# A change to a kernel

A Trainium2 kernel in raw Bass. Each change is traced through the code before it is run; then its result is given, and at the end why.

## The inputs

From the reference program:

~~~python
kernel_name = 'mk_dlrm_tower_d1_rec_r8_974bc6'
~~~

The reference program's inputs, by name, type and shape:

~~~text
dense_ctx: float32 [1024, 16]
ids: int32 [1024, 32]
tbl_0: float32 [125000, 64]
tbl_1: float32 [1000, 64]
tbl_2: float32 [1250, 64]
tbl_3: float32 [1000, 64]
tbl_4: float32 [1250, 64]
tbl_5: float32 [12500, 64]
tbl_6: float32 [1250, 64]
tbl_7: float32 [12500, 64]
tbl_8: float32 [1250, 64]
tbl_9: float32 [1000, 64]
tbl_10: float32 [1000, 64]
tbl_11: float32 [1000, 64]
tbl_12: float32 [1250, 64]
tbl_13: float32 [1250, 64]
tbl_14: float32 [125000, 64]
tbl_15: float32 [125000, 64]
tbl_16: float32 [12500, 64]
tbl_17: float32 [1000, 64]
tbl_18: float32 [12500, 64]
tbl_19: float32 [1000, 64]
tbl_20: float32 [1000, 64]
tbl_21: float32 [1000, 64]
tbl_22: float32 [1000, 64]
tbl_23: float32 [12500, 64]
tbl_24: float32 [12500, 64]
tbl_25: float32 [12500, 64]
tbl_26: float32 [1250, 64]
tbl_27: float32 [1250, 64]
tbl_28: float32 [1000, 64]
tbl_29: float32 [1250, 64]
tbl_30: float32 [1000, 64]
tbl_31: float32 [1250, 64]
W_top1: float32 [544, 512]
b_top1: float32 [512]
W_top2: float32 [512, 256]
b_top2: float32 [256]
W_top3: float32 [256, 1]
L0_rec_kernels: float32 [496, 64, 64]
~~~

## The kernel

This version passes the check below.

~~~python
from contextlib import ExitStack
import concourse.bass as bass
from concourse import mybir
SAMPLES, FEATURES, DIM = 1024, 32, 64
PAIRS = FEATURES * (FEATURES - 1) // 2
DENSE = 16
HIN, H1, H2 = FEATURES + PAIRS + DENSE, 512, 256
ROWS = 128
TILES = SAMPLES // ROWS
GF = 4
GROUPS = FEATURES // GF
GCOLS = GF * DIM
BANK = 512
BANK_PAIRS = BANK // DIM
UNIT_PAIRS = 16
UNIT_COLS = UNIT_PAIRS * DIM
Y_SLOTS = 3
T_SLOTS = 3
XT_SLOTS = 4
XT_AHEAD = 3
BLOCKS = 2
CHUNK_PAIRS = 16
CHUNK_COLS = CHUNK_PAIRS * DIM
CHUNKS = PAIRS // CHUNK_PAIRS
K_SLOTS = 3
KB = -(-HIN // 128)
KLAST = HIN - (KB - 1) * 128
ACT_SHARE = 0.33
EXTRAS = 5
def first_pair(i):
    return i * (FEATURES - 1) - i * (i - 1) // 2
def plan_units():
    steps = []
    for r in range(GROUPS):
        g = GROUPS - 1 - r
        rows = [i for i in range(GF * g + GF - 1, GF * g - 1, -1) if i < FEATURES - 1]
        units, small = [], []
        def close():
            if small:
                p0 = first_pair(small[-1])
                units.append((p0, sum(FEATURES - 1 - i for i in small),
                              [(i, i + 1, FEATURES - 1 - i, first_pair(i) - p0) for i in reversed(small)]))
                small.clear()
        for i in rows:
            n = FEATURES - 1 - i
            if sum(FEATURES - 1 - k for k in small) + n > UNIT_PAIRS:
                close()
            if n <= UNIT_PAIRS:
                small.append(i)
            else:
                half = (n + 1) // 2
                units.append((first_pair(i), half, [(i, i + 1, half, 0)]))
                units.append((first_pair(i) + half, n - half, [(i, i + 1 + half, n - half, 0)]))
        close()
        steps.append(units)
    return steps
STEPS = plan_units()
UNITS = [(r, unit) for r, step in enumerate(STEPS) for unit in step]
UPT = len(UNITS)
assert UPT % Y_SLOTS == 0 and UPT % T_SLOTS == 0
FIRST_UNIT = [sum(len(s) for s in STEPS[:r]) for r in range(GROUPS)]
ACT_PAIRS = [round(unit[1] * ACT_SHARE) for _, unit in UNITS]
ACT_SUMS = [sum(1 for a in ACT_PAIRS[:u + 1] if a) for u in range(UPT)]
APT = ACT_SUMS[-1]
CHUNK_OF = [(PAIRS - 1 - unit[0]) // CHUNK_PAIRS for _, unit in UNITS]
def tower_kernel(nc, dense_ctx, ids, tables, W1, b1, W2, b2, W3, K, out):
    f32, f32r, i32 = mybir.dt.float32, mybir.dt.float32r, mybir.dt.int32
    ALU = mybir.AluOpType
    ACT = mybir.ActivationFunctionType
    X_AXIS = mybir.AxisListType.X
    ids_v = ids.rearrange("(t p) f -> t p f", p=ROWS)
    dense_v = dense_ctx.rearrange("(t p) c -> t p c", p=ROWS)
    out_v = out.rearrange("(m k p) o -> m p (k o)", k=2, p=ROWS)
    ctx = ExitStack()
    with ctx:
        def sb(name, shape, dt):
            return ctx.enter_context(nc.sbuf_tensor(name, shape, dt))
        def ps(name, cols):
            return ctx.enter_context(nc.psum_tensor(name, [128, cols], f32))
        def sem(name):
            return ctx.enter_context(nc.semaphore(name))
        k_split = sb("k_split", [128, PAIRS * DIM], f32r)
        x = sb("x", [128, 2, FEATURES * DIM], f32)
        x_hi = sb("x_hi", [128, BLOCKS, GF, 2, DIM], f32r)
        x_lo = sb("x_lo", [128, BLOCKS, GF, 2, DIM], f32r)
        xt_hi = sb("xt_hi", [128, XT_SLOTS, GF, ROWS], f32r)
        xt_lo = sb("xt_lo", [128, XT_SLOTS, GF, ROWS], f32r)
        prod = sb("prod", [128, T_SLOTS, UNIT_COLS], f32)
        h_in = sb("h_in", [128, 2, HIN], f32)
        scratch = sb("scratch", [128, K_SLOTS * CHUNK_COLS], f32)
        hin_t = scratch[:, 0:KB * 256].rearrange("p (k b) -> p k b", k=KB)
        h1_t = scratch[:, KB * 256:KB * 256 + 4 * 256].rearrange("p (k b) -> p k b", k=4)
        h2_t = scratch[:, KB * 256 + 4 * 256:KB * 256 + 6 * 256].rearrange("p (k b) -> p k b", k=2)
        w1 = sb("w1", [128, KB, H1], f32)
        w2 = sb("w2", [128, H1 // 128, H2], f32)
        w3 = sb("w3", [128, H2 // 128], f32)
        bias1 = sb("bias1", [128, H1 // 128], f32)
        bias2 = sb("bias2", [128, H2 // 128], f32)
        ids_sb = sb("ids_sb", [128, 2, FEATURES], i32)
        ident = sb("ident", [128, 128], f32)
        ident_r = sb("ident_r", [128, 128], f32r)
        y_out = sb("y_out", [128, 2], f32)
        y = [ps(f"y{n}", UNIT_COLS) for n in range(Y_SLOTS)]
        aux_a, aux_b = ps("aux_a", BANK), ps("aux_b", BANK)
        ident_made = sem("ident_made")
        ident_ready = sem("ident_ready")
        k_in = [sem(f"k_in{n}") for n in range(K_SLOTS)]
        k_hi_done = sem("k_hi_done")
        k_ready = sem("k_ready")
        weights_in = sem("weights_in")
        ids_in = [sem(f"ids_in{n}") for n in range(2)]
        gathered = [[sem(f"gathered{k}_{r}") for r in range(GROUPS)] for k in range(2)]
        x_hi_done = sem("x_hi_done")
        x_lo_done = sem("x_lo_done")
        xt_filled = sem("xt_filled")
        xt_ready = sem("xt_ready")
        y_ready = sem("y_ready")
        prod_done = sem("prod_done")
        dve_summed = sem("dve_summed")
        act_summed = sem("act_summed")
        z_done = sem("z_done")
        dense_in = [sem(f"dense_in{n}") for n in range(2)]
        mlp_filled = sem("mlp_filled")
        mlp_drained = sem("mlp_drained")
        out_done = sem("out_done")
        block = ctx.enter_context(nc.Block())
        def wait(eng, semaphore, value):
            if not isinstance(value, int) or value > 0:
                eng.wait_ge(semaphore, value)
        def turned_of(m, half):
            return m * EXTRAS + 1 + half
        def layer(m, n):
            return m * EXTRAS + 2 + n
        def twice(cols):
            return cols.rearrange("b (f k d) -> b f k d", f=GF, k=1).to_broadcast([128, GF, 2, DIM])
        def pairs_of_tiles(eng, body):
            body(0, True, False)
            with eng.Fori(1, TILES // 2 - 1) as m:
                body(m, False, False)
            body(TILES // 2 - 1, False, True)
        @block.sync
        def _(sp):
            for c in range(CHUNKS):
                if c >= K_SLOTS:
                    sp.wait_ge(k_ready, c - K_SLOTS + 1)
                p0 = PAIRS - (c + 1) * CHUNK_PAIRS
                src = K[p0:p0 + CHUNK_PAIRS].rearrange("p d e -> d p e")
                s = c % K_SLOTS
                for lane in (0, DIM):
                    dst = scratch[lane:lane + DIM, s * CHUNK_COLS:(s + 1) * CHUNK_COLS]
                    sp.dma_start(dst.rearrange("d (p e) -> d p e", e=DIM), src).then_inc(k_in[s], 16)
            full = (KB - 1) * 128
            sp.dma_start(w1[:, 0:KB - 1, :], W1[0:full].rearrange("(k p) n -> p k n", p=128)).then_inc(weights_in, 16)
            sp.dma_start(w1[0:KLAST, KB - 1, :], W1[full:HIN]).then_inc(weights_in, 16)
            sp.dma_start(w2[:, :, :], W2.rearrange("(k p) n -> p k n", p=128)).then_inc(weights_in, 16)
            sp.dma_start(w3[:, :], W3.rearrange("(k p) o -> p (k o)", p=128), allow_slow_non_contiguous=True).then_inc(weights_in, 16)
            sp.dma_start(bias1[:, :], b1.rearrange("(k p) -> p k", p=128), allow_slow_non_contiguous=True).then_inc(weights_in, 16)
            sp.dma_start(bias2[:, :], b2.rearrange("(k p) -> p k", p=128), allow_slow_non_contiguous=True).then_inc(weights_in, 16)
            def body(m, first, last):
                for k in range(2):
                    if not first:
                        sp.wait_ge(mlp_filled, turned_of(m - 1, k))
                    sp.dma_start(h_in[:, k, FEATURES + PAIRS:HIN], dense_v[2 * m + k]).then_inc(dense_in[k], 16)
                if not first:
                    store(m - 1)
            def store(m):
                sp.wait_ge(mlp_drained, layer(m, 3))
                sp.dma_start(out_v[m], y_out[:, :], allow_slow_non_contiguous=True).then_inc(out_done, 16)
            pairs_of_tiles(sp, body)
            store(TILES // 2 - 1)
            sp.wait_ge(out_done, 16 * (TILES // 2))
        @block.gpsimd
        def _(pool):
            nc.gpsimd.memset(ident[:, :], 0.0).then_inc(ident_made, 1)
            pool.wait_ge(ident_made, 1)
            nc.gpsimd.affine_select(out=ident[:, :], in_=ident[:, :], compare_op=ALU.not_equal, fill=1.0,
                                    base=0, pattern=[[-1, 128]], channel_multiplier=1).then_inc(ident_made, 1)
            def load_ids(t, k):
                pool.dma_start(ids_sb[:, k, :], ids_v[t]).then_inc(ids_in[k], 16)
            def gather(k, r):
                g = GROUPS - 1 - r
                for f in range(GF * g, GF * g + GF):
                    nc.gpsimd.indirect_dma_start(
                        x[:, k, f * DIM:(f + 1) * DIM], None, tables[f],
                        bass.IndirectOffsetOnAxis(ap=ids_sb[:, k, f:f + 1], axis=0)).then_inc(gathered[k][r], 16)
            def low_part(m, k, r):
                q = (2 * m + k) * GROUPS + r
                g = GROUPS - 1 - r
                wait(pool, gathered[k][r], (m + 1) * 16 * GF)
                wait(pool, x_hi_done, q + 1)
                wait(pool, xt_filled, q + 1 - BLOCKS)
                nc.gpsimd.tensor_tensor(x_lo[:, r % BLOCKS], twice(x[:, k, g * GCOLS:(g + 1) * GCOLS]),
                                        x_hi[:, r % BLOCKS].bitcast(f32), ALU.subtract).then_inc(x_lo_done, 1)
            def next_tile(m, k, m2, k2, more):
                if more:
                    load_ids(2 * m + k + 2, k)
                wait(pool, ids_in[k2], (m2 + 1) * 16)
                before = 2 * m2 + k2 - 1
                wait(pool, prod_done, (before) * UPT)
                wait(pool, z_done, before)
                pool.nop(nofuse=True)
                for r in range(GROUPS // 2):
                    gather(k2, r)
                low_part(m2, k2, 0)
                gather(k2, 4)
                low_part(m2, k2, 1)
                gather(k2, 5)
                low_part(m2, k2, 2)
                gather(k2, 6)
                gather(k2, 7)
                low_part(m2, k2, 3)
                for r in range(4, GROUPS):
                    low_part(m2, k2, r)
            load_ids(0, 0)
            load_ids(1, 1)
            pool.wait_ge(ids_in[0], 16)
            for r in range(GROUPS + 1):
                if r < GROUPS:
                    gather(0, r)
                if r:
                    low_part(0, 0, r - 1)
            def body(m, first, last):
                next_tile(m, 0, m, 1, not last)
                if not last:
                    next_tile(m, 1, m + 1, 0, True)
            pairs_of_tiles(pool, body)
        @block.tensor
        def _(pe):
            def transpose_x(m, k, r, behind_mlp):
                q = (2 * m + k) * GROUPS + r
                wait(pe, x_lo_done, q + 1)
                wait(pe, xt_ready, q)
                if behind_mlp is not None:
                    pe.wait_ge(mlp_drained, behind_mlp)
                for part, bank in ((x_hi, aux_a), (x_lo, aux_b)):
                    for f in range(GF):
                        rows = part[:, r % BLOCKS, f].rearrange("b k d -> b (k d)")
                        last = nc.tensor.matmul(bank[:, f * ROWS:(f + 1) * ROWS], rows, ident_r[:, :],
                                                start=True, stop=True)
                last.then_inc(xt_filled, 1)
            def units(m, k, r, first):
                t = 2 * m + k
                q = t * GROUPS + r
                wait(pe, xt_ready, q + 1)
                for n, (p0, pairs, segments) in enumerate(STEPS[r]):
                    u = FIRST_UNIT[r] + n
                    if first and k == 0:
                        pe.wait_ge(k_ready, CHUNK_OF[u] + 1)
                    wait(pe, prod_done, t * UPT + u + 1 - Y_SLOTS)
                    dst = y[u % Y_SLOTS]
                    for i, _, count, place in segments:
                        cuts = [place] + [c for c in (BANK_PAIRS,) if place < c < place + count] + [place + count]
                        for part in (xt_hi, xt_lo):
                            for a, b in zip(cuts, cuts[1:]):
                                last = nc.tensor.matmul(
                                    dst[:, a * DIM:b * DIM], part[:, r % XT_SLOTS, i % GF, :],
                                    k_split[:, (p0 + a) * DIM:(p0 + b) * DIM],
                                    start=part is xt_hi, stop=part is xt_lo)
                    last.then_inc(y_ready, 1)
            def transpose_h(m, k):
                t = 2 * m + k
                wait(pe, dve_summed, (t + 1) * UPT)
                wait(pe, act_summed, (t + 1) * APT)
                wait(pe, z_done, t + 1)
                wait(pe, dense_in[k], (m + 1) * 16)
                for b in range(KB - 1):
                    nc.tensor.transpose(aux_a[:, b * ROWS:(b + 1) * ROWS], h_in[:, k, b * 128:(b + 1) * 128], ident[:, :])
                nc.tensor.transpose(aux_b[0:KLAST, 0:ROWS], h_in[:, k, (KB - 1) * 128:HIN], ident[:, :])\
                    .then_inc(mlp_filled, 1)
            def layer1(m):
                pe.wait_ge(mlp_drained, turned_of(m, 1))
                for n in range(H1 // 128):
                    dst = (aux_a, aux_b)[n // 2][:, n % 2 * 256:n % 2 * 256 + 256]
                    for b in range(KB):
                        rows = 128 if b < KB - 1 else KLAST
                        last = nc.tensor.matmul(dst, w1[0:rows, b, n * 128:(n + 1) * 128], hin_t[0:rows, b, :],
                                                start=b == 0, stop=b == KB - 1)
                last.then_inc(mlp_filled, 1)
            def layer2(m):
                pe.wait_ge(mlp_drained, layer(m, 1))
                for n in range(H2 // 128):
                    for b in range(H1 // 128):
                        last = nc.tensor.matmul(aux_a[:, n * 256:(n + 1) * 256], w2[:, b, n * 128:(n + 1) * 128],
                                                h1_t[:, b, :], start=b == 0, stop=b == H1 // 128 - 1)
                last.then_inc(mlp_filled, 1)
            def layer3(m):
                pe.wait_ge(mlp_drained, layer(m, 2))
                for k in range(2):
                    for b in range(H2 // 128):
                        last = nc.tensor.matmul(aux_a[:, k:k + 1], h2_t[:, b, k * ROWS:(k + 1) * ROWS],
                                                w3[:, b:b + 1], start=b == 0, stop=b == H2 // 128 - 1)
                last.then_inc(mlp_filled, 1)
            def body(m, first, last):
                behind = None
                for s in range(2 * GROUPS):
                    k, r = divmod(s, GROUPS)
                    units(m, k, r, first)
                    a = s + XT_AHEAD
                    if a < 2 * GROUPS:
                        transpose_x(m, a // GROUPS, a % GROUPS, behind)
                        behind = None
                    elif not last:
                        transpose_x(m + 1, 0, a % GROUPS, behind)
                        behind = None
                    now = (2 * m + (s + XT_AHEAD) // GROUPS) * GROUPS + (s + XT_AHEAD) % GROUPS + 1
                    if k == 0 and r >= 4 and not first:
                        wait(pe, xt_ready, now)
                        if r == 4:
                            transpose_h(m - 1, 1)
                            behind = turned_of(m - 1, 1)
                        else:
                            (layer1, layer2, layer3)[r - 5](m - 1)
                            behind = layer(m - 1, r - 4)
                    if k == 1 and r == 4:
                        wait(pe, xt_ready, now)
                        transpose_h(m, 0)
                        behind = turned_of(m, 0)
            pe.wait_ge(ident_ready, 1)
            for r in range(XT_AHEAD):
                transpose_x(0, 0, r, None)
            pe.wait_ge(ident_made, 2)
            body(0, True, False)
            pe.wait_ge(weights_in, 6 * 16)
            with pe.Fori(1, TILES // 2 - 1) as m:
                body(m, False, False)
            body(TILES // 2 - 1, False, True)
            m = TILES // 2 - 1
            transpose_h(m, 1)
            layer1(m)
            layer2(m)
            layer3(m)
        @block.vector
        def _(dve):
            dve.wait_ge(ident_made, 2)
            nc.vector.tensor_copy(ident_r[:, :], ident[:, :]).then_inc(ident_ready, 1)
            split = [0]
            def split_k(upto):
                while split[0] <= min(upto, CHUNKS - 1):
                    c = split[0]
                    split[0] += 1
                    p0 = PAIRS - (c + 1) * CHUNK_PAIRS
                    cols = k_split[DIM:128, p0 * DIM:p0 * DIM + CHUNK_COLS]
                    s = c % K_SLOTS
                    dve.wait_ge(k_hi_done, c + 1)
                    nc.vector.tensor_tensor(cols, scratch[DIM:128, s * CHUNK_COLS:(s + 1) * CHUNK_COLS],
                                            cols.bitcast(f32), ALU.subtract).then_inc(k_ready, 1)
            def sum_unit(t, k, u):
                p0, pairs, _ = UNITS[u][1]
                mine = pairs - ACT_PAIRS[u]
                dve.wait_ge(prod_done, t * UPT + u + 1)
                nc.vector.tensor_reduce(
                    h_in[:, k, FEATURES + p0:FEATURES + p0 + mine],
                    prod[:, u % T_SLOTS, 0:mine * DIM].rearrange("b (p e) -> b p e", e=DIM),
                    X_AXIS, ALU.add).then_inc(dve_summed, 1)
            def body(m, first, last):
                for k in range(2):
                    t = 2 * m + k
                    if not first:
                        dve.wait_ge(mlp_filled, turned_of(m - 1, k))
                    for u, (r, (p0, pairs, segments)) in enumerate(UNITS):
                        if first and k == 0:
                            split_k(CHUNK_OF[min(u + 3, UPT - 1)])
                        if u == FIRST_UNIT[r]:
                            dve.wait_ge(gathered[k][r], (m + 1) * 16 * GF)
                        dve.wait_ge(y_ready, t * UPT + u + 1)
                        before = u - T_SLOTS
                        wait(dve, act_summed, t * APT + ACT_SUMS[before] if before >= 0
                             else (t - 1) * APT + ACT_SUMS[before + UPT])
                        wait(dve, dve_summed, t * UPT + before + 1)
                        for n, (i, j, count, place) in enumerate(segments):
                            cols = slice(place * DIM, (place + count) * DIM)
                            done = nc.vector.tensor_tensor(prod[:, u % T_SLOTS, cols], y[u % Y_SLOTS][:, cols],
                                                           x[:, k, j * DIM:(j + count) * DIM], ALU.mult)
                        done.then_inc(prod_done, 1)
                        if u:
                            sum_unit(t, k, u - 1)
                    nc.vector.tensor_reduce(h_in[:, k, 0:FEATURES], x[:, k, :].rearrange("b (f e) -> b f e", e=DIM),
                                            X_AXIS, ALU.add).then_inc(z_done, 1)
                    sum_unit(t, k, UPT - 1)
            pairs_of_tiles(dve, body)
        @block.scalar
        def _(act):
            split = [0]
            def split_k(upto):
                while split[0] <= min(upto, CHUNKS - 1):
                    c = split[0]
                    split[0] += 1
                    p0 = PAIRS - (c + 1) * CHUNK_PAIRS
                    s = c % K_SLOTS
                    act.wait_ge(k_in[s], (c // K_SLOTS + 1) * 32)
                    nc.scalar.activation(k_split[:, p0 * DIM:p0 * DIM + CHUNK_COLS],
                                         scratch[:, s * CHUNK_COLS:(s + 1) * CHUNK_COLS], ACT.Copy)\
                        .then_inc(k_hi_done, 1)
            def high_part(m, k, r):
                q = (2 * m + k) * GROUPS + r
                g = GROUPS - 1 - r
                wait(act, gathered[k][r], (m + 1) * 16 * GF)
                wait(act, xt_filled, q + 1 - BLOCKS)
                wait(act, x_lo_done, q + 1 - BLOCKS)
                nc.scalar.activation(x_hi[:, r % BLOCKS], twice(x[:, k, g * GCOLS:(g + 1) * GCOLS]), ACT.Copy)\
                    .then_inc(x_hi_done, 1)
            def keep_x(m, k, r, first):
                q = (2 * m + k) * GROUPS + r
                wait(act, xt_filled, q + 1)
                nc.scalar.activation(xt_hi[:, r % XT_SLOTS, :, :].rearrange("p f b -> p (f b)"), aux_a[:, :], ACT.Copy)
                nc.scalar.activation(xt_lo[:, r % XT_SLOTS, :, :].rearrange("p f b -> p (f b)"), aux_b[:, :], ACT.Copy)\
                    .then_inc(xt_ready, 1)
            def sum_units(m, k, r, first):
                t = 2 * m + k
                for n, (p0, pairs, _) in enumerate(STEPS[r]):
                    u = FIRST_UNIT[r] + n
                    if first and k == 0:
                        split_k(CHUNK_OF[min(u + 5, UPT - 1)])
                    if not ACT_PAIRS[u]:
                        continue
                    act.wait_ge(prod_done, t * UPT + u + 1)
                    for p in range(pairs - ACT_PAIRS[u], pairs):
                        cols = prod[:, u % T_SLOTS, p * DIM:(p + 1) * DIM]
                        done = nc.scalar.activation(cols, cols, ACT.Copy,
                                                    accum_out=h_in[:, k, FEATURES + p0 + p:FEATURES + p0 + p + 1])
                    done.then_inc(act_summed, 1)
            def keep_h(m, k):
                act.wait_ge(mlp_filled, turned_of(m, k))
                nc.scalar.activation(hin_t[:, 0:KB - 1, k * ROWS:(k + 1) * ROWS],
                                     aux_a[:, :].rearrange("p (b c) -> p b c", b=KB - 1), ACT.Copy)
                nc.scalar.activation(hin_t[0:KLAST, KB - 1, k * ROWS:(k + 1) * ROWS], aux_b[0:KLAST, 0:ROWS], ACT.Copy)\
                    .then_inc(mlp_drained, 1)
            def relu1(m):
                act.wait_ge(mlp_filled, layer(m, 1))
                for n in range(H1 // 128):
                    src = (aux_a, aux_b)[n // 2][:, n % 2 * 256:n % 2 * 256 + 256]
                    done = nc.scalar.activation(h1_t[:, n, :], src, ACT.Relu, bias=bias1[:, n:n + 1])
                done.then_inc(mlp_drained, 1)
            def relu2(m):
                act.wait_ge(mlp_filled, layer(m, 2))
                for n in range(H2 // 128):
                    done = nc.scalar.activation(h2_t[:, n, :], aux_a[:, n * 256:(n + 1) * 256], ACT.Relu,
                                                bias=bias2[:, n:n + 1])
                done.then_inc(mlp_drained, 1)
            def keep_y(m):
                act.wait_ge(mlp_filled, layer(m, 3))
                wait(act, out_done, m * 16)
                nc.scalar.activation(y_out[:, :], aux_a[:, 0:2], ACT.Copy).then_inc(mlp_drained, 1)
            def body(m, first, last):
                for s in range(2 * GROUPS):
                    k, r = divmod(s, GROUPS)
                    a = s + XT_AHEAD + 1
                    if a < 2 * GROUPS:
                        high_part(m, a // GROUPS, a % GROUPS)
                    elif not last:
                        high_part(m + 1, 0, a % GROUPS)
                    if r == 0 and not first:
                        act.wait_ge(mlp_filled, turned_of(m - 1, k))
                    sum_units(m, k, r, first)
                    a = s + XT_AHEAD
                    if a < 2 * GROUPS:
                        keep_x(m, a // GROUPS, a % GROUPS, first)
                    elif not last:
                        keep_x(m + 1, 0, a % GROUPS, first)
                    if k == 0 and r >= 4 and not first:
                        if r == 4:
                            keep_h(m - 1, 1)
                        else:
                            (relu1, relu2, keep_y)[r - 5](m - 1)
                    if k == 1 and r == 4:
                        keep_h(m, 0)
            high_part(0, 0, 0)
            high_part(0, 0, 1)
            split_k(CHUNK_OF[2])
            keep_x(0, 0, 0, True)
            high_part(0, 0, 2)
            keep_x(0, 0, 1, True)
            high_part(0, 0, 3)
            keep_x(0, 0, 2, True)
            body(0, True, False)
            act.wait_ge(weights_in, 6 * 16)
            with act.Fori(1, TILES // 2 - 1) as m:
                body(m, False, False)
            body(TILES // 2 - 1, False, True)
            m = TILES // 2 - 1
            keep_h(m, 1)
            relu1(m)
            relu2(m)
            keep_y(m)
_INS = ["dense_ctx", "ids"] + [f"tbl_{f}" for f in range(32)] + ["W_top1", "b_top1", "W_top2", "b_top2", "W_top3",
                                                                "L0_rec_kernels"]
_OUT = ((1024, 1), "float32")
def kernel(**inputs):
    import numpy as _np
    import concourse.bacc as _bacc
    from concourse import mybir as _mybir
    from concourse.bass_utils import run_bass_kernel_spmd as _run
    nc = _bacc.Bacc("TRN2", target_bir_lowering=False, num_devices=1)
    arrays, args = {}, {}
    for name in _INS:
        a = _np.ascontiguousarray(inputs[name])
        arrays[f"in_{name}_dram"] = a
        args[name] = nc.dram_tensor(f"in_{name}_dram", a.shape, _mybir.dt.from_np(a.dtype), kind="ExternalInput").ap()
    out = nc.dram_tensor("out_0_dram", _OUT[0], _mybir.dt.from_np(_np.dtype(_OUT[1])), kind="ExternalOutput").ap()
    tower_kernel(nc, args["dense_ctx"], args["ids"], [args[f"tbl_{f}"] for f in range(32)], args["W_top1"],
                 args["b_top1"], args["W_top2"], args["b_top2"], args["W_top3"], args["L0_rec_kernels"], out)
    r = _run(nc, [arrays], core_ids=[0])
    return r.results[0]["out_0_dram"]
~~~

## The check

Each version is built for the chip and then run in the instruction-level simulator with its race detector on. The run must end, and the outputs must be finite and agree with the reference within bounds. A version can fail by a data race, a semaphore race, a deadlock, NaN or inf, wrong values, a read of memory that it has not written, or a refusal by the build. The simulator fills memory that was never written with NaN and refuses most reads of bytes that still belong to an earlier tile.

## Change 1, to the kernel above

~~~diff
--- before.py
+++ after.py
@@ -17,7 +17,6 @@
 Y_SLOTS = 3
 T_SLOTS = 3
 XT_SLOTS = 4
-XT_AHEAD = 3
 BLOCKS = 2
 CHUNK_PAIRS = 16
 CHUNK_COLS = CHUNK_PAIRS * DIM
@@ -26,7 +25,8 @@
 KB = -(-HIN // 128)
 KLAST = HIN - (KB - 1) * 128
 ACT_SHARE = 0.33
-EXTRAS = 5
+L1_PIECES, L2_PIECES = H1 // 128, H2 // 128
+MLP_USES = 2 + L1_PIECES + L2_PIECES + 1
 def first_pair(i):
     return i * (FEATURES - 1) - i * (i - 1) // 2
 def plan_units():
@@ -62,7 +62,16 @@
 ACT_PAIRS = [round(unit[1] * ACT_SHARE) for _, unit in UNITS]
 ACT_SUMS = [sum(1 for a in ACT_PAIRS[:u + 1] if a) for u in range(UPT)]
 APT = ACT_SUMS[-1]
+TURN_AT = [29 - UPT, 33 - UPT, 37 - UPT, 1, 4, 8, 13, 20]
+HIGH_AT = [max(TURN_AT[r] - 6, (TURN_AT + [p - UPT for p in TURN_AT])[r - 2] - 1) for r in range(GROUPS)]
+HIGH_AT[0], HIGH_AT[1] = TURN_AT[0] - 6, TURN_AT[1] - 6
+MLP_AT = [[(10, ("h", 1)), (15, ("l1", 0)), (17, ("l1", 1)), (22, ("l1", 2)), (24, ("l1", 3)), (26, ("l2", 0)),
+           (31, ("l2", 1)), (35, ("l3", 0))], [(10, ("h", 0))]]
 CHUNK_OF = [(PAIRS - 1 - unit[0]) // CHUNK_PAIRS for _, unit in UNITS]
+def plan_tile(k):
+    aux = sorted([(p % UPT, ("x", int(p < 0), r)) for r, p in enumerate(TURN_AT)] + MLP_AT[k])
+    high = sorted(((p % UPT, (int(p < 0), r)) for r, p in enumerate(HIGH_AT)), key=lambda e: (e[0], -e[1][0], e[1][1]))
+    return aux, high
 def tower_kernel(nc, dense_ctx, ids, tables, W1, b1, W2, b2, W3, K, out):
     f32, f32r, i32 = mybir.dt.float32, mybir.dt.float32r, mybir.dt.int32
     ALU = mybir.AluOpType
@@ -128,9 +137,10 @@
             if not isinstance(value, int) or value > 0:
                 eng.wait_ge(semaphore, value)
         def turned_of(m, half):
-            return m * EXTRAS + 1 + half
-        def layer(m, n):
-            return m * EXTRAS + 2 + n
+            return m * MLP_USES + 1 + half
+        def part_of(m, part):
+            kind, n = part
+            return m * MLP_USES + 1 + n + {"h": 0, "l1": 2, "l2": 2 + L1_PIECES, "l3": 2 + L1_PIECES + L2_PIECES}[kind]
         def twice(cols):
             return cols.rearrange("b (f k d) -> b f k d", f=GF, k=1).to_broadcast([128, GF, 2, DIM])
         def pairs_of_tiles(eng, body):
@@ -164,7 +174,7 @@
                 if not first:
                     store(m - 1)
             def store(m):
-                sp.wait_ge(mlp_drained, layer(m, 3))
+                sp.wait_ge(mlp_drained, part_of(m, ("l3", 0)))
                 sp.dma_start(out_v[m], y_out[:, :], allow_slow_non_contiguous=True).then_inc(out_done, 16)
             pairs_of_tiles(sp, body)
             store(TILES // 2 - 1)
@@ -191,72 +201,79 @@
                 wait(pool, xt_filled, q + 1 - BLOCKS)
                 nc.gpsimd.tensor_tensor(x_lo[:, r % BLOCKS], twice(x[:, k, g * GCOLS:(g + 1) * GCOLS]),
                                         x_hi[:, r % BLOCKS].bitcast(f32), ALU.subtract).then_inc(x_lo_done, 1)
-            def next_tile(m, k, m2, k2, more):
+            def x_free(m2, k2):
+                wait(pool, ids_in[k2], (m2 + 1) * 16)
+                before = 2 * m2 + k2 - 1
+                wait(pool, prod_done, before * UPT)
+                wait(pool, z_done, before)
+                pool.nop(nofuse=True)
+            def tile(m, k, m2, k2, more, first, last):
+                if not first:
+                    low_part(m, k, 3)
+                    low_part(m, k, 4)
+                if not last:
+                    x_free(m2, k2)
+                    gather(k2, 0)
+                if not first:
+                    low_part(m, k, 5)
+                if not last:
+                    gather(k2, 1)
+                if not first:
+                    low_part(m, k, 6)
+                if not last:
+                    gather(k2, 2)
+                    gather(k2, 3)
+                low_part(m, k, 7)
                 if more:
                     load_ids(2 * m + k + 2, k)
-                wait(pool, ids_in[k2], (m2 + 1) * 16)
-                before = 2 * m2 + k2 - 1
-                wait(pool, prod_done, (before) * UPT)
-                wait(pool, z_done, before)
-                pool.nop(nofuse=True)
-                for r in range(GROUPS // 2):
-                    gather(k2, r)
-                low_part(m2, k2, 0)
-                gather(k2, 4)
-                low_part(m2, k2, 1)
-                gather(k2, 5)
-                low_part(m2, k2, 2)
-                gather(k2, 6)
-                gather(k2, 7)
-                low_part(m2, k2, 3)
-                for r in range(4, GROUPS):
-                    low_part(m2, k2, r)
+                if not last:
+                    gather(k2, 4)
+                    gather(k2, 5)
+                    gather(k2, 6)
+                    low_part(m2, k2, 0)
+                    gather(k2, 7)
+                    low_part(m2, k2, 1)
+                    low_part(m2, k2, 2)
             load_ids(0, 0)
             load_ids(1, 1)
             pool.wait_ge(ids_in[0], 16)
-            for r in range(GROUPS + 1):
-                if r < GROUPS:
-                    gather(0, r)
+            for r in range(GROUPS):
+                gather(0, r)
                 if r:
                     low_part(0, 0, r - 1)
             def body(m, first, last):
-                next_tile(m, 0, m, 1, not last)
-                if not last:
-                    next_tile(m, 1, m + 1, 0, True)
+                tile(m, 0, m, 1, not last, first, False)
+                tile(m, 1, m + 1, 0, not last, False, last)
             pairs_of_tiles(pool, body)
         @block.tensor
         def _(pe):
-            def transpose_x(m, k, r, behind_mlp):
+            def transpose_x(m, k, r):
                 q = (2 * m + k) * GROUPS + r
                 wait(pe, x_lo_done, q + 1)
-                wait(pe, xt_ready, q)
-                if behind_mlp is not None:
-                    pe.wait_ge(mlp_drained, behind_mlp)
                 for part, bank in ((x_hi, aux_a), (x_lo, aux_b)):
                     for f in range(GF):
                         rows = part[:, r % BLOCKS, f].rearrange("b k d -> b (k d)")
                         last = nc.tensor.matmul(bank[:, f * ROWS:(f + 1) * ROWS], rows, ident_r[:, :],
                                                 start=True, stop=True)
                 last.then_inc(xt_filled, 1)
-            def units(m, k, r, first):
+            def make_y(m, k, u, first):
                 t = 2 * m + k
-                q = t * GROUPS + r
-                wait(pe, xt_ready, q + 1)
-                for n, (p0, pairs, segments) in enumerate(STEPS[r]):
-                    u = FIRST_UNIT[r] + n
-                    if first and k == 0:
-                        pe.wait_ge(k_ready, CHUNK_OF[u] + 1)
-                    wait(pe, prod_done, t * UPT + u + 1 - Y_SLOTS)
-                    dst = y[u % Y_SLOTS]
-                    for i, _, count, place in segments:
-                        cuts = [place] + [c for c in (BANK_PAIRS,) if place < c < place + count] + [place + count]
-                        for part in (xt_hi, xt_lo):
-                            for a, b in zip(cuts, cuts[1:]):
-                                last = nc.tensor.matmul(
-                                    dst[:, a * DIM:b * DIM], part[:, r % XT_SLOTS, i % GF, :],
-                                    k_split[:, (p0 + a) * DIM:(p0 + b) * DIM],
-                                    start=part is xt_hi, stop=part is xt_lo)
-                    last.then_inc(y_ready, 1)
+                r, (p0, pairs, segments) = UNITS[u]
+                if u == FIRST_UNIT[r]:
+                    wait(pe, xt_ready, t * GROUPS + r + 1)
+                if first and k == 0:
+                    pe.wait_ge(k_ready, CHUNK_OF[u] + 1)
+                wait(pe, prod_done, t * UPT + u + 1 - Y_SLOTS)
+                dst = y[u % Y_SLOTS]
+                for i, _, count, place in segments:
+                    cuts = [place] + [c for c in (BANK_PAIRS,) if place < c < place + count] + [place + count]
+                    for part in (xt_hi, xt_lo):
+                        for a, b in zip(cuts, cuts[1:]):
+                            last = nc.tensor.matmul(
+                                dst[:, a * DIM:b * DIM], part[:, r % XT_SLOTS, i % GF, :],
+                                k_split[:, (p0 + a) * DIM:(p0 + b) * DIM],
+                                start=part is xt_hi, stop=part is xt_lo)
+                last.then_inc(y_ready, 1)
             def transpose_h(m, k):
                 t = 2 * m + k
                 wait(pe, dve_summed, (t + 1) * UPT)
@@ -267,68 +284,69 @@
                     nc.tensor.transpose(aux_a[:, b * ROWS:(b + 1) * ROWS], h_in[:, k, b * 128:(b + 1) * 128], ident[:, :])
                 nc.tensor.transpose(aux_b[0:KLAST, 0:ROWS], h_in[:, k, (KB - 1) * 128:HIN], ident[:, :])\
                     .then_inc(mlp_filled, 1)
-            def layer1(m):
-                pe.wait_ge(mlp_drained, turned_of(m, 1))
-                for n in range(H1 // 128):
-                    dst = (aux_a, aux_b)[n // 2][:, n % 2 * 256:n % 2 * 256 + 256]
-                    for b in range(KB):
-                        rows = 128 if b < KB - 1 else KLAST
-                        last = nc.tensor.matmul(dst, w1[0:rows, b, n * 128:(n + 1) * 128], hin_t[0:rows, b, :],
-                                                start=b == 0, stop=b == KB - 1)
+            def layer1(m, n):
+                if n == 0:
+                    pe.wait_ge(mlp_drained, turned_of(m, 1))
+                for b in range(KB):
+                    rows = 128 if b < KB - 1 else KLAST
+                    last = nc.tensor.matmul(aux_a[:, 0:256], w1[0:rows, b, n * 128:(n + 1) * 128],
+                                            hin_t[0:rows, b, :], start=b == 0, stop=b == KB - 1)
                 last.then_inc(mlp_filled, 1)
-            def layer2(m):
-                pe.wait_ge(mlp_drained, layer(m, 1))
-                for n in range(H2 // 128):
-                    for b in range(H1 // 128):
-                        last = nc.tensor.matmul(aux_a[:, n * 256:(n + 1) * 256], w2[:, b, n * 128:(n + 1) * 128],
-                                                h1_t[:, b, :], start=b == 0, stop=b == H1 // 128 - 1)
+            def layer2(m, n):
+                if n == 0:
+                    pe.wait_ge(mlp_drained, part_of(m, ("l1", L1_PIECES - 1)))
+                for b in range(H1 // 128):
+                    last = nc.tensor.matmul(aux_a[:, 0:256], w2[:, b, n * 128:(n + 1) * 128],
+                                            h1_t[:, b, :], start=b == 0, stop=b == H1 // 128 - 1)
                 last.then_inc(mlp_filled, 1)
-            def layer3(m):
-                pe.wait_ge(mlp_drained, layer(m, 2))
+            def layer3(m, _):
+                pe.wait_ge(mlp_drained, part_of(m, ("l2", L2_PIECES - 1)))
                 for k in range(2):
                     for b in range(H2 // 128):
                         last = nc.tensor.matmul(aux_a[:, k:k + 1], h2_t[:, b, k * ROWS:(k + 1) * ROWS],
                                                 w3[:, b:b + 1], start=b == 0, stop=b == H2 // 128 - 1)
                 last.then_inc(mlp_filled, 1)
+            mlp = {"h": transpose_h, "l1": layer1, "l2": layer2, "l3": layer3}
             def body(m, first, last):
-                behind = None
-                for s in range(2 * GROUPS):
-                    k, r = divmod(s, GROUPS)
-                    units(m, k, r, first)
-                    a = s + XT_AHEAD
-                    if a < 2 * GROUPS:
-                        transpose_x(m, a // GROUPS, a % GROUPS, behind)
-                        behind = None
-                    elif not last:
-                        transpose_x(m + 1, 0, a % GROUPS, behind)
-                        behind = None
-                    now = (2 * m + (s + XT_AHEAD) // GROUPS) * GROUPS + (s + XT_AHEAD) % GROUPS + 1
-                    if k == 0 and r >= 4 and not first:
-                        wait(pe, xt_ready, now)
-                        if r == 4:
-                            transpose_h(m - 1, 1)
-                            behind = turned_of(m - 1, 1)
-                        else:
-                            (layer1, layer2, layer3)[r - 5](m - 1)
-                            behind = layer(m - 1, r - 4)
-                    if k == 1 and r == 4:
-                        wait(pe, xt_ready, now)
-                        transpose_h(m, 0)
-                        behind = turned_of(m, 0)
+                before = ("x", 0, 2)
+                for k in range(2):
+                    aux, _ = plan_tile(k)
+                    for u in range(UPT + 1):
+                        for _, part in [e for e in aux if e[0] == u]:
+                            if part[0] == "x" and part[1] and last and k:
+                                continue
+                            if part[0] != "x" and first and k == 0:
+                                continue
+                            if before[0] == "x":
+                                wait(pe, xt_ready, (2 * m + before[1]) * GROUPS + before[2] + 1)
+                            else:
+                                pe.wait_ge(mlp_drained, part_of(m - 1 + k, before))
+                            if part[0] == "x":
+                                ahead = k + part[1]
+                                transpose_x(m + ahead // 2, ahead % 2, part[2])
+                                before = ("x", ahead, part[2])
+                            else:
+                                mlp[part[0]](m - 1 + k, part[1])
+                                before = part
+                        if u < UPT:
+                            make_y(m, k, u, first)
             pe.wait_ge(ident_ready, 1)
-            for r in range(XT_AHEAD):
-                transpose_x(0, 0, r, None)
+            for r in range(3):
+                wait(pe, xt_ready, r)
+                transpose_x(0, 0, r)
             pe.wait_ge(ident_made, 2)
             body(0, True, False)
             pe.wait_ge(weights_in, 6 * 16)
             with pe.Fori(1, TILES // 2 - 1) as m:
                 body(m, False, False)
-            body(TILES // 2 - 1, False, True)
             m = TILES // 2 - 1
-            transpose_h(m, 1)
-            layer1(m)
-            layer2(m)
-            layer3(m)
+            body(m, False, True)
+            before = None
+            for part in [("h", 1)] + [part for _, part in MLP_AT[0][1:]]:
+                if before:
+                    pe.wait_ge(mlp_drained, part_of(m, before))
+                mlp[part[0]](m, part[1])
+                before = part
         @block.vector
         def _(dve):
             dve.wait_ge(ident_made, 2)
@@ -399,89 +417,78 @@
                 wait(act, x_lo_done, q + 1 - BLOCKS)
                 nc.scalar.activation(x_hi[:, r % BLOCKS], twice(x[:, k, g * GCOLS:(g + 1) * GCOLS]), ACT.Copy)\
                     .then_inc(x_hi_done, 1)
-            def keep_x(m, k, r, first):
+            def keep_x(m, k, r):
                 q = (2 * m + k) * GROUPS + r
                 wait(act, xt_filled, q + 1)
                 nc.scalar.activation(xt_hi[:, r % XT_SLOTS, :, :].rearrange("p f b -> p (f b)"), aux_a[:, :], ACT.Copy)
                 nc.scalar.activation(xt_lo[:, r % XT_SLOTS, :, :].rearrange("p f b -> p (f b)"), aux_b[:, :], ACT.Copy)\
                     .then_inc(xt_ready, 1)
-            def sum_units(m, k, r, first):
-                t = 2 * m + k
-                for n, (p0, pairs, _) in enumerate(STEPS[r]):
-                    u = FIRST_UNIT[r] + n
-                    if first and k == 0:
-                        split_k(CHUNK_OF[min(u + 5, UPT - 1)])
-                    if not ACT_PAIRS[u]:
-                        continue
-                    act.wait_ge(prod_done, t * UPT + u + 1)
-                    for p in range(pairs - ACT_PAIRS[u], pairs):
-                        cols = prod[:, u % T_SLOTS, p * DIM:(p + 1) * DIM]
-                        done = nc.scalar.activation(cols, cols, ACT.Copy,
-                                                    accum_out=h_in[:, k, FEATURES + p0 + p:FEATURES + p0 + p + 1])
-                    done.then_inc(act_summed, 1)
+            def sum_unit(m, k, u, first):
+                if first and k == 0:
+                    split_k(CHUNK_OF[min(u + 5, UPT - 1)])
+                if not ACT_PAIRS[u]:
+                    return
+                p0, pairs, _ = UNITS[u][1]
+                act.wait_ge(prod_done, (2 * m + k) * UPT + u + 1)
+                for p in range(pairs - ACT_PAIRS[u], pairs):
+                    cols = prod[:, u % T_SLOTS, p * DIM:(p + 1) * DIM]
+                    done = nc.scalar.activation(cols, cols, ACT.Copy,
+                                                accum_out=h_in[:, k, FEATURES + p0 + p:FEATURES + p0 + p + 1])
+                done.then_inc(act_summed, 1)
             def keep_h(m, k):
                 act.wait_ge(mlp_filled, turned_of(m, k))
                 nc.scalar.activation(hin_t[:, 0:KB - 1, k * ROWS:(k + 1) * ROWS],
                                      aux_a[:, :].rearrange("p (b c) -> p b c", b=KB - 1), ACT.Copy)
                 nc.scalar.activation(hin_t[0:KLAST, KB - 1, k * ROWS:(k + 1) * ROWS], aux_b[0:KLAST, 0:ROWS], ACT.Copy)\
                     .then_inc(mlp_drained, 1)
-            def relu1(m):
-                act.wait_ge(mlp_filled, layer(m, 1))
-                for n in range(H1 // 128):
-                    src = (aux_a, aux_b)[n // 2][:, n % 2 * 256:n % 2 * 256 + 256]
-                    done = nc.scalar.activation(h1_t[:, n, :], src, ACT.Relu, bias=bias1[:, n:n + 1])
-                done.then_inc(mlp_drained, 1)
-            def relu2(m):
-                act.wait_ge(mlp_filled, layer(m, 2))
-                for n in range(H2 // 128):
-                    done = nc.scalar.activation(h2_t[:, n, :], aux_a[:, n * 256:(n + 1) * 256], ACT.Relu,
-                                                bias=bias2[:, n:n + 1])
-                done.then_inc(mlp_drained, 1)
-            def keep_y(m):
-                act.wait_ge(mlp_filled, layer(m, 3))
+            def relu1(m, n):
+                act.wait_ge(mlp_filled, part_of(m, ("l1", n)))
+                nc.scalar.activation(h1_t[:, n, :], aux_a[:, 0:256], ACT.Relu, bias=bias1[:, n:n + 1])\
+                    .then_inc(mlp_drained, 1)
+            def relu2(m, n):
+                act.wait_ge(mlp_filled, part_of(m, ("l2", n)))
+                nc.scalar.activation(h2_t[:, n, :], aux_a[:, 0:256], ACT.Relu, bias=bias2[:, n:n + 1])\
+                    .then_inc(mlp_drained, 1)
+            def keep_y(m, _):
+                act.wait_ge(mlp_filled, part_of(m, ("l3", 0)))
                 wait(act, out_done, m * 16)
                 nc.scalar.activation(y_out[:, :], aux_a[:, 0:2], ACT.Copy).then_inc(mlp_drained, 1)
+            mlp = {"h": keep_h, "l1": relu1, "l2": relu2, "l3": keep_y}
             def body(m, first, last):
-                for s in range(2 * GROUPS):
-                    k, r = divmod(s, GROUPS)
-                    a = s + XT_AHEAD + 1
-                    if a < 2 * GROUPS:
-                        high_part(m, a // GROUPS, a % GROUPS)
-                    elif not last:
-                        high_part(m + 1, 0, a % GROUPS)
-                    if r == 0 and not first:
-                        act.wait_ge(mlp_filled, turned_of(m - 1, k))
-                    sum_units(m, k, r, first)
-                    a = s + XT_AHEAD
-                    if a < 2 * GROUPS:
-                        keep_x(m, a // GROUPS, a % GROUPS, first)
-                    elif not last:
-                        keep_x(m + 1, 0, a % GROUPS, first)
-                    if k == 0 and r >= 4 and not first:
-                        if r == 4:
-                            keep_h(m - 1, 1)
-                        else:
-                            (relu1, relu2, keep_y)[r - 5](m - 1)
-                    if k == 1 and r == 4:
-                        keep_h(m, 0)
+                for k in range(2):
+                    aux, high = plan_tile(k)
+                    for u in range(UPT):
+                        for _, (ahead, r) in [e for e in high if e[0] == u]:
+                            if ahead and last and k:
+                                continue
+                            high_part(m + (k + ahead) // 2, (k + ahead) % 2, r)
+                        for _, part in [e for e in aux if e[0] == u + 1 or e[0] == 0 == u]:
+                            if part[0] == "x":
+                                if part[1] and last and k:
+                                    continue
+                                keep_x(m + (k + part[1]) // 2, (k + part[1]) % 2, part[2])
+                            elif not (first and k == 0):
+                                mlp[part[0]](m - 1 + k, part[1])
+                        if u == 0 and not first:
+                            act.wait_ge(mlp_filled, turned_of(m - 1, k))
+                        sum_unit(m, k, u, first)
             high_part(0, 0, 0)
             high_part(0, 0, 1)
             split_k(CHUNK_OF[2])
-            keep_x(0, 0, 0, True)
+            keep_x(0, 0, 0)
             high_part(0, 0, 2)
-            keep_x(0, 0, 1, True)
+            keep_x(0, 0, 1)
             high_part(0, 0, 3)
-            keep_x(0, 0, 2, True)
+            keep_x(0, 0, 2)
+            high_part(0, 0, 4)
             body(0, True, False)
             act.wait_ge(weights_in, 6 * 16)
             with act.Fori(1, TILES // 2 - 1) as m:
                 body(m, False, False)
-            body(TILES // 2 - 1, False, True)
             m = TILES // 2 - 1
-            keep_h(m, 1)
-            relu1(m)
-            relu2(m)
-            keep_y(m)
+            body(m, False, True)
+            for part in [("h", 1)] + [part for _, part in MLP_AT[0][1:]]:
+                mlp[part[0]](m, part[1])
 _INS = ["dense_ctx", "ids"] + [f"tbl_{f}" for f in range(32)] + ["W_top1", "b_top1", "W_top2", "b_top2", "W_top3",
                                                                 "L0_rec_kernels"]
 _OUT = ((1024, 1), "float32")
~~~

### Trace

1. Hunks in order.
 - Constants: XT_AHEAD and EXTRAS go; MLP_USES, TURN_AT, HIGH_AT, MLP_AT and `plan_tile` arrive.
 - Numbering: `turned_of` and `part_of` number mlp_filled and mlp_drained; `store` follows.
 - Pool: gathers, low parts and `load_ids` reordered (x, ids_sb, x_lo).
 - PE: `transpose_x` loses its xt_ready wait, `units` becomes `make_y`, layers 1 and 2 are cut into pieces in aux_a, and `body` gains a `before` chain.
 - ACT: high, keep and sum work ordered by unit; relu in pieces.

2. Tables. Units per group are 1, 2, 4, 4, 7, 8, 8, 8, so UPT = 42 and FIRST_UNIT = [0,1,3,7,11,18,26,34]. TURN_AT = [-13,-9,-5,1,4,8,13,20], taken modulo 42 as 29, 33, 37, 1, 4, 8, 13, 20. HIGH_AT = [-19,-15,-11,-5,-2,2,7,14], or 23, 27, 31, 37, 40, 2, 7, 14. The prologues must therefore cover high 0–4 and transposes 0–2. They do: ACT issues `high_part(0, 0, 4)` last, and PE loops `range(3)`.

3. Numbering. MLP_USES = 2+4+2+1 = 9. `part_of` gives h 1 and 2, l1 3–6, l2 7–8, l3 9, plus 9m. Each part increments mlp_filled once and mlp_drained once. PE issues h0 in k = 1 of body m, then h1, l1, l2, l3 in k = 0 of body m+1. That is the counting order, and ACT walks the same sorted list.

4. Can a transpose overwrite aux_a or aux_b before ACT has read it, now that `wait(pe, xt_ready, q)` is gone? Before each aux use PE waits for the previous one. At the start of body m, `before = ("x", 0, 2)` gives 16m+3, the last transpose of the previous body. At the k = 0 to k = 1 border `before` is ("x",1,2), giving (2m+1)*8+3. `part_of(m - 1 + k, before)` would be wrong if an MLP part crossed that border, but the last aux entry of k = 0 is x at 37. Between l1 1 (17) and l1 2 (22) sits x 7 (20), which waits on l1 1's drain. After l2 0 (26) comes x at 29, then l2 1 at 31. The chain has no gap inside a body.

5. Tail: `before = None` ahead of the final h1, although the last transpose was x 7 of tile 7 (29, 33 and 37 are skipped). `make_y` at unit 34 has already waited on `xt_ready, t * GROUPS + r + 1`, 64. That keep is finished, so the bank is free.

6. xt slots: keep r overwrites slot r % 4, last read by the units of the transpose four earlier. r=3 at 1: previous group 7, units 34–41 issued. r=4 at 4: unit 0. r=5 at 8: units 1–2. r=6 at 13: 3–6. r=7 at 20: 7–10. Next 0 at 29: 11–17. Next 1 at 33: 18–25. Next 2 at 37: 26–33. All precede the transpose on PE, and the Trainium skill's TensorE page states that matmuls start and complete in program order, so xt_filled covers those reads.

7. x_hi and x_lo slots: `high_part` still waits xt_filled and x_lo_done at q-1, `low_part` x_hi_done q+1 and xt_filled q-1. Each high position follows the transpose two earlier: 2 after 1, 7 after 4, 14 after 8, 23 after 13, 27 after 20, 31 after 29, 37 after 33, 40 after 37. No stall in that ring.

8. Pool, x overwritten too early? For tile t+1, `x_free` waits prod_done t*42 and z_done t, so tile t-1's products and z are finished. Its high and low reads feed y through x_lo_done and xt_ready, so prod_done covers them. In `tile(0, 0, …)` before = 0 and x[1] is fresh.

9. ids_sb: `load_ids(2 * m + k + 2, k)` now follows `low_part(m, k, 7)`. By then Pool has waited gathered[k][r] for r = 0..7 (in the first tile, 0–6 in the prologue), so every gather reading that slot has landed. Next-tile ids: tile(m,0) loads those used by tile(m,1). Tile 1's ids come from the prologue. Closed.

10. Does Pool block the loop? Low 3 and 4 come before `x_free`; they need x_hi at 37 and 40 and xt_filled at 33 and 37, all from the previous tile. `x_free` needs that tile's products and z, and the next tile's ids. Low 5, 6, 7 then serve PE positions 8, 13, 20. Next low 2 needs transpose next 0 at 29, which needs low next 0, issued earlier. High next 4 at 40 needs gather 4, issued after low 7. No cycle.

11. ACT against PE: keep at p comes before `sum_unit(p-1)`. PE reaches p after `make_y(p-1)`, which needs product p-4, hence ACT sum p-7; ACT has done p-2. At position 10, h waits for sums of the previous tile only. No cycle.

12. First tile and K chunks: DVE at u = 0 asks for chunk CHUNK_OF[3] = 2, while the ACT prologue splits only 0–1, and ACT first waits in keep 3. PE's `make_y(0)` needs k_ready 1, satisfied by DVE's chunk 0; transpose 3 needs x_lo 4, which Pool supplies. Keep 3 then finishes and `sum_unit(0)` splits up to chunk 3, whose slot 0 is released by k_ready 1. Later, `make_y(u)` needs at most CHUNK_OF[u], already split by `sum_unit(u-1)`. The stall resolves.

13. h_in reuse: ACT waits `mlp_filled, turned_of(m - 1, k)` just before `sum_unit` 0, after keep 3, which does not touch h_in; DVE and sync waits are unchanged. hin_t aliases scratch; its first write follows h0's transpose, hence tile 0's units and k_ready 31.

14. MLP buffers: l1 pieces read hin_t after `turned_of(m, 1)`, layer 2 waits l1 3, layer 3 waits l2 1. Relu writes of h1_t wait on mlp_filled, beyond the previous layer 2's increments. Each piece is 256 fp32 in one bank with its own start. The weights_in waits still precede the first layer.

15. Forecast: nothing found. The riskiest new access is h1 writing aux_a at the tail without a chained wait; unit 34's xt_ready wait closes it. The first-tile chunk stall is next and resolves. A pass is expected.

Verdict before the run: it passes the check (chance of passing: 88 in 100).

### Result

The version passed the check.

## Why change 1 passed

A near version failed with a data race:

~~~text
RaceCondition: Single-core race (core 0)
WRITE(ids_sb) without proper synchronization with prior op READ(ids_sb) that updates gathered0_7 to 16, but this WRITE only waited on gathered0_7 >= 0. The current op is SDMA packets on SWDGE queue 0 (qPoolDynamic) engines 0,1,2,3,4,5,6,7,8,9,10,11,12,13,14,15 (#34 on engine 0).
Prior Instruction I-316 :  PL DMACopy out=[dt.float32@x_set:[[4096, 128], [1, 64]]] in=[dt.float32@in_tbl_0_dram_set:[[64, 125000], [1, 64]], dt.int32@ids_sb_set:[[64, 128], [1, 1]], R[Pool_last_index_314]] queue=qPoolDynamic mode=Copy oob_is_err=True cce_op=AluOpType.bypass single_packet=False ant_dge_precooked=False  update:S[gathered0_7]+=16
[cut]
~~~

From that version to this one:

~~~diff
--- before.py
+++ after.py
@@ -202,7 +202,5 @@
                 nc.gpsimd.tensor_tensor(x_lo[:, r % BLOCKS], twice(x[:, k, g * GCOLS:(g + 1) * GCOLS]),
                                         x_hi[:, r % BLOCKS].bitcast(f32), ALU.subtract).then_inc(x_lo_done, 1)
-            def next_rows(m, k, m2, k2, more):
-                if more:
-                    load_ids(2 * m + k + 2, k)
+            def x_free(m2, k2):
                 wait(pool, ids_in[k2], (m2 + 1) * 16)
                 before = 2 * m2 + k2 - 1
@@ -215,5 +213,5 @@
                     low_part(m, k, 4)
                 if not last:
-                    next_rows(m, k, m2, k2, more)
+                    x_free(m2, k2)
                     gather(k2, 0)
                 if not first:
@@ -227,4 +225,6 @@
                     gather(k2, 3)
                 low_part(m, k, 7)
+                if more:
+                    load_ids(2 * m + k + 2, k)
                 if not last:
                     gather(k2, 4)
~~~

The easiest place to break is `ids_sb`. `load_ids(2 * m + k + 2, k)` overwrites `ids_sb[:, k, :]`, and every `gather(k, r)` of the current tile reads that slot through `ids_sb[:, k, f:f + 1]`. The line that keeps it right is `low_part(m, k, 7)`, printed just before `if more:`. It waits `gathered[k][r]` for `(m + 1) * 16 * GF`, which is 64 in the first tile. Groups 0 to 6 have been waited for by then: in the first tile the prologue's `low_part(0, 0, r - 1)` reaches r = 6.

The near version called `load_ids` from `next_rows`, ahead of that line. Its message says exactly this: the WRITE of ids_sb "only waited on gathered0_7 >= 0", against a read that brings gathered0_7 to 16. Instruction I-316 reads in_tbl_0, so it is the first gather of group 7 of slot 0.

The rule comes from the message and the Trainium skill's DMA page: placing both DMAs on the same queue is not a substitute for waiting on the first one's completion semaphore, so here the gathers' completion semaphores are what orders the load after their reads. In later tiles the near order had waited only up to group 4, so groups 5 to 7 would likely be open too (not run). The kernel before the change loaded first, but every `next_tile` ended with `low_part` 7, and the prologue did as well.

The trace in hindsight. The forecast was right. Step 9 decided it: it ties `load_ids` to the waits on `gathered[k][r]` for r = 0..7 and to the prologue's 0 to 6, the very point on which the near version failed. The last step names the tail's h1 write as riskiest instead, but step 9 had already closed the ids slot. The pass settles the doubts of steps 10 to 12 about blocking for this simulated run; it shows nothing about the chip.

To carry over. When a Pool load that refills an index buffer is moved among gathers, check that the same engine has waited for the full completion count of every gather reading that slot, including the last group in the first tile after a shortened prologue.
